# A change to a kernel

A Trainium2 kernel in Tile for eight cores. Each change is traced through the code before it is run; then its result is given, and at the end why.

## The inputs

From the reference program:

~~~python
kernel_name = 'mk_adj_ffn_d1_adj_r2_6c1e4a'
~~~

The reference program's inputs, by name, type and shape, before any split over the cores:

~~~text
x: bfloat16 [2048, 512]
adj: bfloat16 [2048, 2048]
L0_gnn_W_seq: bfloat16 [512, 512]
L0_gnn_a1: bfloat16 [32]
L0_gnn_a2: bfloat16 [32]
L0_gnn_W_out: bfloat16 [512, 512]
L0_gnn_b_out: bfloat16 [512]
L0_ffn_g1: bfloat16 [512]
L0_ffn_w_qkv: bfloat16 [512, 1536]
L0_ffn_w_o: bfloat16 [512, 512]
L0_ffn_g2: bfloat16 [512]
L0_ffn_w_router: bfloat16 [512, 8]
L0_ffn_w1: bfloat16 [8, 512, 1024]
L0_ffn_w2: bfloat16 [8, 1024, 512]
~~~

## The kernel

This version passes the check below. Parts that the changes do not touch are left out, as marked.

~~~python
import numpy as np
from concourse import mybir
import concourse.bass as bass
from concourse.masks import make_causal_mask
F32 = mybir.dt.float32
F16 = mybir.dt.float16
BF = mybir.dt.bfloat16
ALU = mybir.AluOpType
ACT = mybir.ActivationFunctionType
AX = mybir.AxisListType
CORES = ("core_a", "core_b", "hbm")
RG = [list(range(8))]
SB = 6.7
ISQ = float(1.0 / np.sqrt(32.0))
MOFF = float(60.0 * np.sqrt(32.0))
LMAX = 1e33
def input_shard_spec():
    return {"x": (CORES, None), "adj": (CORES, None)}
def _rope_tables():
    theta = (10000.0 ** (-2.0 * (np.arange(16, dtype=np.float32) / np.float32(32)))).astype(np.float32)
    fr = np.arange(2048, dtype=np.float32)[None, :] * np.repeat(theta, 2)[:, None]
    c = np.cos(fr).astype(np.float32)
    s = np.sin(fr).astype(np.float32)
    return np.tile(c, (4, 1)), np.tile(s, (4, 1))
def _mk_table():
    mk = np.zeros((128, 8), np.float32)
    for a in range(2):
        for r in range(8):
            mk[64 * a + r, r] = 1.0
        mk[64 * a + 8, :] = -1.0
    return mk
def _sel_tables():
    sm = np.zeros((128, 4, 128), np.float32)
    sh = np.zeros((128, 4, 16), np.float32)
    for g in range(4):
        for q in range(4):
            sm[32 * q:32 * q + 32, g, 64 * (q // 2) + 2 * g + q % 2] = 1.0
            sh[32 * q:32 * q + 32, g, 4 * g + q] = 1.0
    return np.concatenate([sm.reshape(128, 512), sh.reshape(128, 64)], 1).astype(np.float16)
def _rot_table():
    r = np.zeros((128, 128), np.float32)
    for i in range(64):
        r[2 * i + 1, 2 * i] = -1.0
        r[2 * i, 2 * i + 1] = 1.0
    return r.astype(np.float16)
def kernel(tc, ins, outs):
    nc = tc.nc
    I = {k.replace("L0_", ""): v for k, v in ins.items()}
# ... lines 49 to 54 left out
    iot = nc.inline_tensor(np.tile(np.arange(1, 129, dtype=np.float16), (128, 1)), name="iot")
    idt = nc.inline_tensor(np.tile(np.arange(2048, dtype=np.float32), (128, 1)), name="idt")
    tokt = nc.inline_tensor(np.ascontiguousarray(np.arange(2048, dtype=np.float32).reshape(16, 128).T), name="tokt")
    gdr = nc.dram_tensor("gdr", [8, 2048], F32)
# ... lines 59 to 63 left out
    def gate(dma, after):
        tc.add_manual_dep(dma.ins, after.ins.name, mybir.DependencyInfo(mybir.DependencyClass.Sync, mybir.DependencyReason.DATA), reason="pace")
        return dma
    def bc(ap, shape):
        return ap.to_broadcast(shape)
# ... lines 69 to 72 left out
    ):
# ... lines 74 to 77 left out
        PS = {}
        def open_acc(nb, name):
            PS["ctx"] = tc.psum_pool(name=name, bufs=nb)
            PS["pool"] = PS["ctx"].__enter__()
        def close_acc():
            PS["ctx"].__exit__(None, None, None)
        def acc(shape=(128, 512), dt=F32):
            return PS["pool"].tile(list(shape), dt, name="acc")
# ... lines 86 to 88 left out
        xo = pp.tile([128, 2, 512], BF, name="xo")
        nc.sync.dma_start(out=xo[:], in_=I["x"].rearrange("(t p) f -> p t f", p=128))
        wseq = ga.tile([128, 4, 512], BF, name="wseq")
        nc.sync.dma_start(out=wseq[:], in_=I["gnn_W_seq"].rearrange("(k p) f -> p k f", p=128))
        av = ga.tile([128, 2], BF, name="av")
        nc.scalar.dma_start(out=av[:, 0:1], in_=I["gnn_a1"][:].unsqueeze(0).to_broadcast([4, 32]).unsqueeze(2))
        nc.scalar.dma_start(out=av[:, 1:2], in_=I["gnn_a2"][:].unsqueeze(0).to_broadcast([4, 32]).unsqueeze(2))
        sel = ga.tile([128, 576], F16, name="sel")
        nc.scalar.dma_start(out=sel[:], in_=selt[:, :])
        mk = ga.tile([128, 8], F32, name="mk")
        nc.scalar.dma_start(out=mk[:], in_=mkt[:, :])
        adj = ga.tile([128, 2, 2048], BF, name="adj")
        for t in range(2):
            nc.sync.dma_start(out=adj[:, t, :], in_=I["adj"][t * 128:(t + 1) * 128, :])
        ib = pp.tile([128, 128], BF, name="ib")
        i16 = pp.tile([128, 128], F16, name="i16")
        nc.gpsimd.memset(ib[:], 0.0)
        nc.gpsimd.affine_select(out=ib[:], in_=ib[:], compare_op=ALU.not_equal, fill=1.0, base=0, pattern=[[-1, 128]], channel_multiplier=1)
        cm = pp.tile([128, 128], BF, name="cm")
        make_causal_mask(nc, cm[:], mask_val=-1e30)
        onesb = pp.tile([128, 128], BF, name="onesb")
        nc.vector.memset(onesb[:], 1.0)
        um = pp.tile([128, 128], BF, name="um")
        nc.gpsimd.affine_select(out=um[:], in_=onesb[:], compare_op=ALU.is_gt, fill=0.0, base=0, pattern=[[1, 128]], channel_multiplier=-1)
        nhalf = pp.tile([128, 2], F32, name="nhalf")
        nc.vector.memset(nhalf[:], -0.5)
        rot = mq.tile([128, 128], F16, name="rot")
        nc.scalar.dma_start(out=rot[:], in_=rott[:, :])
        ALLE = {mybir.EngineType.PE, mybir.EngineType.Activation, mybir.EngineType.DVE, mybir.EngineType.Pool}
        def layernorm_stats(src_of_t, name, eps):
            mv = pp.tile([128, 2, 2], F32, name=name + "mv")
            for t in range(2):
                s6 = wk.tile([128, 6], F32, name="s6")
                nc.vector.bn_stats(out=s6[:], in_=src_of_t(t))
                nc.vector.bn_aggr(out=mv[:, t, :], in_=s6[:])
            rs = pp.tile([128, 2], F32, name=name + "rs")
            tmp = pp.tile([128, 2], F32, name=name + "tp")
            nc.vector.tensor_scalar(out=tmp[:], in0=mv[:, :, 1], scalar1=eps, scalar2=None, op0=ALU.add)
            nc.gpsimd.tensor_tensor(out=rs[:], in0=tmp[:], in1=nhalf[:], op=ALU.pow)
            return mv, rs
        def transpose_to(dst, src16):
            for t in range(2):
                pt = acc((128, 4, 128), F16)
                for k in range(4):
                    nc.tensor.transpose(pt[:, k, :], src16[:, t, k * 128:(k + 1) * 128], i16[:])
                if t == 0:
                    nc.vector.tensor_copy(dst[:, :, 0:128], pt[:])
                else:
                    nc.scalar.copy(dst[:, :, 128:256], pt[:])
        QK = mh.tile([128, 8, 2, 256], F16, name="QK")
        va1 = mh.tile([128, 16, 2, 33], F16, name="va1")
        a1m = ga.tile([128, 4, 128], F16, name="a1m")
        a2m = ga.tile([128, 4, 128], F16, name="a2m")
        a2h = ga.tile([128, 4, 16], F16, name="a2h")
        avf = ga.tile([128, 2], F32, name="avf")
        gr = ga.tile([128, 8, 256], F16, name="gr")
        gr_o = ga.tile([128, 256], F16, name="gr_o")
        ev_o = ga.tile([128, 2, 534], F16, name="ev_o")
        evh_o = ev_o[:, :, 0:528].rearrange("p t (h d) -> p t h d", h=16)
        evt = [ga.tile([128, 8, 534], F16, name="ev%d" % t) for t in range(2)]
        ev = [e[:, :, 0:528].rearrange("p r (h d) -> p r h d", h=16) for e in evt]
        xn = ga.tile([128, 2, 512], F16, name="xn")
        xnT = ga.tile([128, 4, 256], F16, name="xnT")
        seqT = ga.tile([128, 4, 256], F16, name="seqT")
        sc = ga.tile([128, 2, 256], F32, name="sc")
        sej = ga.tile([128, 2, 16], F32, name="sej")
        ej = ga.tile([128, 2, 16], F32, name="ej")
        cexp = ga.tile([128, 256], F16, name="cexp")
        fx = ga.tile([128, 1], F32, name="fx")
        deg = ga.tile([128, 2], F32, name="deg")
        am = ga.tile([128, 16, 256], F16, name="am")
        cal = ga.tile([128, 6, 256], F16, name="cal")
        selb = ga.tile([128, 2, 128], F16, name="selb")
        cB = ga.tile([128, 4, 256], F16, name="cB")
        V, A, G, T = nc.vector, nc.scalar, nc.gpsimd, nc.tensor
        with tc.manual_schedule(engines=ALLE):
# ... lines 165 to 184 left out
            pv_ = [pz.tile([128, 512], F32, name="z") for _ in range(2)]
            for k in range(4):
                T.matmul(pv_[0][:], lhsT=xnT[:, k, 0:128], rhs=wseq[:, k, :], start=(k == 0), stop=(k == 3))
            pss = pz.tile([128, 2, 256], F32, name="z")
# ... lines 189 to 194 left out
            pss1 = pz.tile([128, 256], F32, name="z")
# ... lines 196 to 208 left out
            f2 = ga.tile([128, 2], F32, name="f2")
# ... lines 210 to 222 left out
        with tc.manual_schedule(engines=ALLE - {mybir.EngineType.Pool}):
# ... lines 224 to 229 left out
            for jt in range(0, 16, 2):
                pt = (acc if jt % 4 else lambda sh, dt: pz.tile(list(sh), dt, name="z"))((128, 4, 128), BF)
# ... lines 232 to 247 left out
        fr = ga.tile([128, 1], F32, name="fr")
        nc.vector.tensor_reduce(out=fr[:], in_=evt[1][:, :, 532:533], axis=AX.XY, op=ALU.max)
        frb = ga.tile([128, 1], BF, name="frb")
        nc.vector.tensor_copy(frb[:], fr[:])
        psf = pz.tile([128, 1], F32, name="z")
        nc.tensor.matmul(psf[:], lhsT=onesb[:], rhs=frb[:], start=True, stop=True)
        gfl = ga.tile([128, 1], mybir.dt.int32, name="gfl")
# ... lines 255 to 258 left out
        LAG = 5
        first = []
        order = list(range(0, 16, 2)) + list(range(1, 16, 2))
        gsc = ga.tile([128, 2, 8, 4], F32, name="gsc")
        with tc.manual_schedule(engines={mybir.EngineType.PE, mybir.EngineType.Activation, mybir.EngineType.DVE, mybir.EngineType.Pool}):
            pend, later = [], []
            def pv(idx, jt, g, halves):
                R, t0 = jt // 2, jt % 2
                for a in range(2):
                    for b in range(2):
                        h = 4 * g + 2 * a + b
                        for it in range(2):
                            dst = accA[it][:, h, :] if g < 3 else accB[:, it, h - 12, :]
                            nc.tensor.matmul(dst, lhsT=halves[a][:, b, it * 128:(it + 1) * 128], rhs=ev[t0][:, R, h, :],
                                             start=(idx == 0 and h == 12 and it == 0), stop=(idx == 15), skip_group_check=True)
            for n in range(64 + LAG):
                if n < 64:
# ... lines 276 to 278 left out
                    if g == 0:
# ... lines 280 to 284 left out
                        quad = ga.tile([128, 2, 2, 256], F16, name="rm", bufs=LAG + 3)
                        q1 = ga.tile([128, 4, 256], F16, name="r1", bufs=4)
                    todo, later = later, []
                    if g < 3:
                        zs = [pz.tile([128, 2, 256], F32, name="z") for _ in range(2)]
# ... lines 290 to 293 left out
                        rm = ga.tile([128, 2, 2, 256], F16, name="rm", bufs=LAG + 3)
                        r1 = ga.tile([128, 4, 256], F16, name="r1", bufs=4)
# ... lines 296 to 319 left out
        wout = ga.tile([128, 4, 512], BF, name="wout")
        gate(nc.sync.dma_start(out=wout[:], in_=I["gnn_W_out"].rearrange("(k p) f -> p k f", p=128)), first[0])
        bout = ga.tile([1, 512], BF, name="bout")
        gate(nc.sync.dma_start(out=bout[:], in_=I["gnn_b_out"][:].unsqueeze(0)), first[0])
        g1T = mq.tile([128, 4], BF, name="g1T")
        gate(nc.sync.dma_start(out=g1T[:], in_=I["ffn_g1"].rearrange("(k p) -> p k", p=128)), first[0])
        g2b = pp.tile([128, 512], BF, name="g2b")
        gate(nc.sync.dma_start(out=g2b[:], in_=I["ffn_g2"][:].unsqueeze(0).to_broadcast([128, 512])), first[0])
        ct = mq.tile([128, 256], F32, name="ct")
        gate(nc.sync.dma_start(out=ct[:], in_=tabc[:, bass.ds(pid * 256, 256)]), first[0])
        st = mq.tile([128, 256], F32, name="st")
        gate(nc.sync.dma_start(out=st[:], in_=tabs[:, bass.ds(pid * 256, 256)]), first[0])
        wqk = mq.tile([128, 4, 8, 2, 2, 32], BF, name="wqk")
# ... lines 333 to 338 left out
        wv = mq.tile([128, 4, 512], BF, name="wv")
        gate(nc.sync.dma_start(out=wv[:], in_=I["ffn_w_qkv"][:, 1024:1536].rearrange("(k p) f -> p k f", p=128)), first[0])
        wo = pp.tile([128, 4, 512], BF, name="wo")
        gate(nc.sync.dma_start(out=wo[:], in_=I["ffn_w_o"].rearrange("(k p) f -> p k f", p=128)), first[0])
        iota1 = pp.tile([128, 128], F16, name="iota1")
# ... lines 344 to 346 left out
        wr = pp.tile([128, 4, 8], BF, name="wr")
        gate(nc.sync.dma_start(out=wr[:], in_=I["ffn_w_router"].rearrange("(k p) f -> p k f", p=128)), first[0])
        hid = ga.tile([128, 2, 512], F16, name="hid")
        rec = ga.tile([128, 2, 16], F32, name="rec")
        with tc.manual_schedule(engines=ALLE):
# ... lines 352 to 357 left out
            junk = pz.tile([128, 512], F32, name="z")
            for _ in range(7):
                T.matmul(junk[:, 0:384], lhsT=i16[:], rhs=hid[:, 0, 0:384], start=True, stop=True)
        with tc.If(gv > 0):
            i32 = ga.tile([128, 128], F32, name="i32")
            nc.vector.tensor_copy(i32[:], ib[:])
            a2r = ga.tile([128, 32], BF, name="a2r")
            nc.sync.dma_start(out=a2r[:], in_=I["gnn_a2"][:].unsqueeze(0).to_broadcast([128, 32]))
            a1h = ga.tile([128, 4, 16], F16, name="a1h")
# ... lines 367 to 371 left out
            s1c = ga.tile([128, 2, 16], F32, name="s1c")
            nc.vector.tensor_copy(s1c[:], s1p[:])
            vr = ga.tile([128, 8, 2, 33], F16, name="vr")
            re = ga.tile([128, 8, 2, 1], F32, name="re")
            vh = ga.tile([128, 8, 2, 32], F16, name="vh")
            pr_ = ga.tile([128, 16, 32], F32, name="ft")
            s2h = ga.tile([128, 16], F32, name="s2h")
            s2w = ga.tile([128, 4, 128], F32, name="s2w")
            s1h = ga.tile([128, 1], F32, name="s1h")
            fm = ga.tile([128, 8], F32, name="fm")
            z_ = ga.tile([128, 512], F32, name="fz")
            t_ = ga.tile([128, 512], F32, name="fy")
            p_ = ga.tile([128, 512], F16, name="fp")
            pT = ga.tile([128, 4, 128], F16, name="fpT")
            zb = pz.tile([128, 512], F32, name="z")
            pt_ = acc((128, 4, 128), F16)
            po = acc((128, 32))
            with tc.For_i(0, 16) as h:
# ... lines 390 to 395 left out
                for it in range(2):
                    V.tensor_copy(s1h[:], s1c[:, it, bass.ds(h, 1)])
                    def score(ch):
                        V.tensor_copy(s2w[:], s2h[:, 4 * ch:4 * ch + 4].unsqueeze(2).to_broadcast([128, 4, 128]))
                        for q in range(4):
                            T.matmul(zb[:, q * 128:(q + 1) * 128], lhsT=s2w[:, q, :], rhs=i32[:], start=True, stop=True)
                        A.activation(z_[:], zb[:], ACT.Identity, bias=s1h[:])
                        V.scalar_tensor_tensor(out=z_[:], in0=z_[:], scalar=0.2, in1=z_[:], op0=ALU.mult, op1=ALU.max)
                        V.tensor_scalar(out=t_[:], in0=adj[:, it, ch * 512:(ch + 1) * 512], scalar1=-1.0, scalar2=65500.0, op0=ALU.add, op1=ALU.mult)
                        V.tensor_tensor(out=z_[:], in0=z_[:], in1=t_[:], op=ALU.add)
                    for ch in range(4):
                        score(ch)
                        V.tensor_reduce(out=fm[:, ch:ch + 1], in_=z_[:], axis=AX.X, op=ALU.max)
                    V.tensor_reduce(out=fm[:, 4:5], in_=fm[:, 0:4], axis=AX.X, op=ALU.max)
                    V.tensor_scalar(out=fm[:, 5:6], in0=fm[:, 4:5], scalar1=-1.0, scalar2=None, op0=ALU.mult)
                    for ch in range(4):
# ... lines 412 to 416 left out
                        for q in range(4):
                            jt = 4 * ch + q
                            T.matmul(po[:], lhsT=pT[:, q, :], rhs=vh[:, jt // 2, jt % 2, :], start=(jt == 0), stop=(jt == 15))
                    V.tensor_reduce(out=fm[:, 6:7], in_=fm[:, 0:4], axis=AX.X, op=ALU.add)
                    V.reciprocal(fm[:, 7:8], fm[:, 6:7])
                    V.tensor_scalar(out=hid[:, it, bass.ds(h * 32, 32)], in0=po[:], scalar1=fm[:, 7:8], scalar2=None, op0=ALU.mult)
        hidT = ga.tile([128, 4, 256], F16, name="hidT")
        x1 = pp.tile([128, 2, 512], F32, name="x1")
        u = pp.tile([128, 2, 512], F32, name="u")
        n1t = mq.tile([128, 2, 512], F16, name="n1t")
        n1T = mq.tile([128, 4, 256], F16, name="n1T")
        v_o = mq.tile([128, 8, 2, 64], F16, name="v_o")
        qk_o = mq.tile([128, 8, 256], F16, name="qk_o")
        mv2 = pp.tile([128, 2, 2], F32, name="mv2")
        w2_ = pp.tile([128, 2], F32, name="w2_")
        va2 = pp.tile([128, 2], F32, name="va2")
        rs2 = pp.tile([128, 2], F32, name="rs2")
        with tc.manual_schedule(engines=ALLE):
            pw = [pz.tile([128, 512], F32, name="z") for _ in range(2)]
            for t in range(2):
                T.matmul(pw[t][:], lhsT=onesb[0:1, :], rhs=bout[:], start=True, stop=False)
            for t in range(2):
                pt = acc((128, 4, 128), F16)
                for k in range(4):
                    T.transpose(pt[:, k, :], hid[:, t, k * 128:(k + 1) * 128], i16[:])
                if t == 0:
                    V.tensor_copy(hidT[:, :, 0:128], pt[:])
                else:
                    A.copy(hidT[:, :, 128:256], pt[:])
            for t in range(2):
                for k in range(4):
                    T.matmul(pw[t][:], lhsT=hidT[:, k, t * 128:(t + 1) * 128], rhs=wout[:, k, :], start=False, stop=(k == 3))
            junk = pz.tile([128, 512], F32, name="z")
            for _ in range(11):
                T.matmul(junk[:], lhsT=ib[:], rhs=wout[:, 0, :], start=True, stop=True)
            rr = [wk.tile([128, 512], F32, name="fb") for _ in range(2)]
            for t in range(2):
                A.activation(rr[t][:], pw[t][:], ACT.Relu, scale=-1.0)
                A.activation(rr[t][:], rr[t][:], ACT.Exp, scale=-1.0)
            def x1a(t):
                V.scalar_tensor_tensor(out=x1[:, t, :], in0=pw[t][:], scalar=0.0, in1=xo[:, t, :], op0=ALU.max, op1=ALU.add)
            def x1b(t):
                V.scalar_tensor_tensor(out=x1[:, t, :], in0=x1[:, t, :], scalar=-1.0, in1=rr[t][:], op0=ALU.add, op1=ALU.add)
            def stats(t):
                s6 = wk.tile([128, 6], F32, name="s6")
                V.bn_stats(out=s6[:], in_=x1[:, t, :])
                V.bn_aggr(out=mv2[:, t, :], in_=s6[:])
                V.tensor_scalar(out=w2_[:, t:t + 1], in0=mv2[:, t, 1:2], scalar1=1.0 + 1e-6, scalar2=1e-11, op0=ALU.mult, op1=ALU.add)
                G.tensor_tensor(out=w2_[:, t:t + 1], in0=w2_[:, t:t + 1], in1=nhalf[:, t:t + 1], op=ALU.pow)
            def n1(t):
                V.tensor_scalar(out=n1t[:, t, :], in0=x1[:, t, :], scalar1=mv2[:, t, 0:1], scalar2=w2_[:, t:t + 1], op0=ALU.subtract, op1=ALU.mult)
                pt = acc((128, 4, 128), F16)
                for k in range(4):
                    T.transpose(pt[:, k, :], n1t[:, t, k * 128:(k + 1) * 128], i16[:])
                return pt
            def n1e(t, pt):
                V.tensor_tensor(out=n1T[:, :, t * 128:(t + 1) * 128], in0=pt[:], in1=g1T[:].unsqueeze(2).to_broadcast([128, 4, 128]), op=ALU.mult)
            def qk(t, h):
                pq_ = acc((128, 4, 128))
                for s_ in range(4):
                    for k in range(4):
                        T.matmul(pq_[:, s_, :], lhsT=wqk[:, k, 4 * h + s_].rearrange("d h a p -> d (h a p)"), rhs=n1T[:, k, t * 128:(t + 1) * 128], start=(k == 0), stop=(k == 3))
                return t, h, pq_
            def ropeab(t, h, pq_):
                ab = ga.tile([128, 2, 2, 256], F16, name="rm", bufs=LAG + 3)[:].rearrange("p a b f -> p a (b f)").rearrange("p a (s f) -> p a s f", s=4)
                for a, tab in enumerate((ct, st)):
                    V.tensor_tensor(out=ab[:, a], in0=pq_[:], in1=tab[:, t * 128:(t + 1) * 128].unsqueeze(1).to_broadcast([128, 4, 128]), op=ALU.mult)
                return t, h, ab
            def rope(t, h, ab):
                pr = pz.tile([128, 4, 128], F32, name="z")
                for a, m in enumerate((i16, rot)):
                    T.matmul(pr[:].rearrange("p s f -> p (s f)"), lhsT=m[:], rhs=ab[:, a].rearrange("p s f -> p (s f)"), start=(a == 0), stop=(a == 1))
                A.copy(qk_o[:, 4 * h:4 * h + 4, t * 128:(t + 1) * 128], pr[:])
            def vmm(t):
                pvv = pz.tile([128, 512], F32, name="z")
                for k in range(4):
                    T.matmul(pvv[:], lhsT=n1T[:, k, t * 128:(t + 1) * 128], rhs=wv[:, k, :], start=(k == 0), stop=(k == 3))
                A.copy(v_o[:, :, t, :], pvv[:].rearrange("p (s f) -> p s f", s=8))
            x1a(0)
            x1a(1)
# ... lines 497 to 518 left out
            junk = pz.tile([128, 512], F32, name="z")
            for _ in range(9):
                T.matmul(junk[:], lhsT=ib[:], rhs=wv[:, 0, :], start=True, stop=True)
        gactx.__exit__(None, None, None)
        zctx.__exit__(None, None, None)
        close_acc()
        va = mh.tile([128, 8, 2, 64], F16, name="va")
        with tc.collective(replica_groups=RG, shared_outs=[QK[0:32], QK[64:96], va[:]], sems=1) as cc:
# ... lines 527 to 532 left out
            cc.wait_inc(sm, n, acquire=[QK[0:32], QK[64:96], va[:]])
        nc.vector.tensor_scalar(out=va2[:], in0=mv2[:, :, 1], scalar1=1e-5, scalar2=None, op0=ALU.add)
        nc.gpsimd.tensor_tensor(out=rs2[:], in0=va2[:], in1=nhalf[:], op=ALU.pow)
        for t in range(2):
            nc.gpsimd.tensor_scalar(out=u[:, t, :], in0=x1[:, t, :], scalar1=mv2[:, t, 0:1], scalar2=rs2[:, t:t + 1], op0=ALU.subtract, op1=ALU.mult)
        after_a2a = nc.scalar.copy(va1[:, :, :, 0:32], va[:].rearrange("p r t (h d) -> p (r t) h d", h=2))
        mqctx.__exit__(None, None, None)
        mwctx = tc.sbuf_pool(name="mw", bufs=1)
        mw = mwctx.__enter__()
        w1s, w2s = {}, {}
        def wtile():
            return mw.tile([128, 4096], BF, name="w", bufs=12)
        def ld_w1(e):
            w = wtile()
            d = nc.sync.dma_start(out=w[:].rearrange("p (k f) -> p k f", k=4), in_=I["ffn_w1"][e].rearrange("(k p) f -> p k f", p=128))
            return w[:].rearrange("p (k f) -> p k f", k=4), d
        def ld_w2(e):
            w = wtile()
            d = nc.sync.dma_start(out=w[:].rearrange("p (k f) -> p k f", k=8), in_=I["ffn_w2"][e].rearrange("(k p) f -> p k f", p=128))
            return w[:].rearrange("p (k f) -> p k f", k=8), d
        def next_load(after=None):
            if not wseq_:
                return
            kind, e = wseq_.pop(0)
            w, d = (ld_w1 if kind == 1 else ld_w2)(e)
            (w1s if kind == 1 else w2s)[e] = w
            if after is not None:
                gate(d, after)
# ... lines 561 to 572 left out
        mxp = mh.tile([128, 8, 2, 2], F32, name="mxp")
        nmx = mh.tile([128, 8, 2, 2], F16, name="nmx")
        yo = mh.tile([128, 16, 64], F16, name="yo")
        lall = mh.tile([128, 8, 2, 2, 1], F32, name="lall")
        mfl = mh.tile([128, 2], F32, name="mfl")
        mfb = mh.tile([128, 1], BF, name="mfb")
        mfi = mh.tile([1, 1], mybir.dt.int32, name="mfi")
        ya = yp.tile([128, 2, 2, 2, 33], F32, name="ya")
        def max_unit(it):
            c = it // 2
            q0 = (it % 2) * 128
            k0, k1 = (0, it + 1) if it < 2 else (max(it - 3, 0), it)
            bw = (k1 - k0) * 128
            zz = [pm2.tile([128, 512], F32, name="mz") for _ in range(2)]
            b = k0
            while b < k1:
                nb = 1 if b % 2 or b + 1 == k1 else 2
                for hh in range(2):
                    hp = 64 * hh
                    nc.tensor.matmul(zz[hh][:, (b - k0) * 128:(b - k0 + nb) * 128], lhsT=QK[hp:hp + 64, c, 0, q0:q0 + 128],
                                     rhs=QK[hp:hp + 64, b // 2, 1, (b % 2) * 128:(b % 2 + nb) * 128], start=(b == k0), stop=True, skip_group_check=(b > k0))
                b += nb
            if it < 2:
                for hh in range(2):
                    nc.tensor.matmul(zz[hh][:, bw - 128:bw], lhsT=ib[:], rhs=cm[:], start=False, stop=True, skip_group_check=True)
            for hh in range(2):
                nc.vector.tensor_reduce(out=mxp[:, c, hh, it % 2:it % 2 + 1], in_=zz[hh][:, 0:bw], axis=AX.X, op=ALU.max)
        def fin_a(c):
            nc.vector.tensor_scalar(out=mxp[:, c], in0=mxp[:, c], scalar1=64000.0, scalar2=None, op0=ALU.min)
            nc.vector.tensor_scalar(out=nmx[:, c], in0=mxp[:, c], scalar1=-1.0, scalar2=-MOFF, op0=ALU.mult, op1=ALU.add)
        def fin_b(c, eng):
            pm = pm2.tile([128, 512], F32, name="mz")
            for hh in range(2):
                dst = 32 + 64 * hh
                for i2 in range(2):
                    nc.tensor.matmul(pm[dst:dst + 1, i2 * 128:(i2 + 1) * 128], lhsT=nmx[:, c, hh, i2:i2 + 1], rhs=i16[:], start=True, stop=True, skip_group_check=True)
            for hh in range(2):
                dst = 32 + 64 * hh
                eng(QK[dst:dst + 1, c, 0, :], pm[dst:dst + 1, 0:256])
        pend = []
        def pv_unit(c, jp, p):
            for d in range(2):
                jt = 2 * jp + d
                for i2 in range(2):
                    if jp == c and d > i2:
                        continue
                    for hh in range(2):
                        nc.tensor.matmul(ya[:, c % 2, i2, hh, :], lhsT=p[:, hh, d * 256 + i2 * 128:d * 256 + i2 * 128 + 128], rhs=va1[:, jt, hh, :],
                                         start=(jt == 0 and i2 == 0 and hh == 0), stop=(jt == 2 * c + i2), skip_group_check=True)
        def norm(c):
            nc.vector.tensor_copy(lall[:, c], ya[:, c % 2, :, :, 32:33])
            rp = wk.tile([128, 2, 2, 1], F32, name="rp", bufs=3)
            nc.vector.reciprocal(rp[:], lall[:, c])
            nc.vector.tensor_tensor(out=yo[:, 2 * c:2 * c + 2, :].rearrange("p i (h d) -> p i h d", h=2), in0=ya[:, c % 2, :, :, 0:32],
                                    in1=rp[:].to_broadcast([128, 2, 2, 32]), op=ALU.mult)
        def flags():
            nc.vector.tensor_reduce(out=mfl[:, 0:1], in_=lall[:, 1:8].rearrange("p c i h o -> p (c i h o)"), axis=AX.X, op=ALU.max)
            nc.vector.tensor_scalar(out=mfb[:], in0=mfl[:, 0:1], scalar1=LMAX, scalar2=None, op0=ALU.is_gt)
        def flags_b():
            pf_ = pm2.tile([128, 512], F32, name="mz")
            nc.tensor.matmul(pf_[0:1, 0:1], lhsT=mfb[:], rhs=onesb[:, 0:1], start=True, stop=True)
            nc.vector.tensor_copy(mfi[:], pf_[0:1, 0:1])
        def exp_unit(c, jp):
            z = acc((128, 2, 512))
            dg = jp == c
            for d in range(2):
                w0 = 128 if dg and d else 0
                for hh in range(2):
                    hp = 64 * hh
                    nc.tensor.matmul(z[:, hh, d * 256 + w0:d * 256 + 256], lhsT=QK[hp:hp + 64, jp, 1, d * 128:d * 128 + 128], rhs=QK[hp:hp + 64, c, 0, w0:256],
                                     start=(d == 0), stop=True, skip_group_check=True)
            p = wk.tile([128, 2, 512], BF, name="pexp", bufs=4)
            if dg:
                for w0 in (0, 384):
                    for hh in range(2):
                        nc.tensor.matmul(z[:, hh, w0:w0 + 128], lhsT=cm[:], rhs=ib[:], start=False, stop=True, skip_group_check=True)
                nc.scalar.activation(p[:, :, 0:256], z[:, :, 0:256], ACT.Exp, scale=ISQ)
                nc.scalar.activation(p[:, :, 384:512], z[:, :, 384:512], ACT.Exp, scale=ISQ)
            else:
                nc.scalar.activation(p[:], z[:], ACT.Exp, scale=ISQ)
            pend.append((c, jp, p))
        with tc.manual_schedule(engines={mybir.EngineType.PE, mybir.EngineType.Activation, mybir.EngineType.DVE}):
            order = (7, 6, 5, 4, 3, 2, 1, 0)
            def warm(n, cols=512):
                j = acc((128, 2, 512))
                for _ in range(n):
                    nc.tensor.matmul(j[:, 0, 0:cols], lhsT=ib[:], rhs=wo[:, 0, 0:cols], start=True, stop=True)
            toks = []
            for i, c in enumerate(order[1:]):
# ... lines 662 to 666 left out
            fin_a(7)
            fin_b(7, nc.scalar.copy)
            warm(2)
            def pv():
                c, jp, p = pend.pop(0)
                pv_unit(c, jp, p)
                if jp == c:
                    norm(c)
                    if c == 1:
                        flags()
            for k, (c, jp) in enumerate(eu):
# ... lines 678 to 680 left out
                while toks and toks[0][0] <= k:
                    _, f, a = toks.pop(0)
                    if f:
                        f(a)
                        if a % 2:
                            fin_a(a // 2)
                    else:
                        fin_b(a, nc.vector.tensor_copy)
            while pend:
# ... lines 690 to 692 left out
        with tc.If(mv > 0):
            qc = wk.tile([128, 2, 512], BF, name="pexp", bufs=4)
            qcf = qc[:, 0, 0:256].bitcast(F16)
            ix = wk.tile([128, 512], F32, name="fa")
            zf = wk.tile([128, 512], F32, name="fb")
            own2 = wk.tile([128, 2], F32, name="gs_")
            fm4 = wk.tile([128, 8], F32, name="e8")
            pq = wk.tile([128, 2, 512], BF, name="pexp", bufs=4)
            pqf = pq[:, 0].bitcast(F16)
            pqT = wk.tile([128, 2, 512], BF, name="pexp", bufs=4)
            pqTf = pqT[:, 0].bitcast(F16).rearrange("p (q f) -> p q f", q=4)
            zp = pm2.tile([128, 512], F32, name="mz")
            tp_ = pm2.tile([128, 4, 128], F16, name="mz")
            op_ = pm2.tile([128, 512], F32, name="mz")
            yov = yo[:].rearrange("p (c q) f -> p c q f", q=2)
            with tc.For_i(0, 8) as c:
                V.tensor_copy(qcf, QK[:, bass.ds(c, 1), 0, :].rearrange("p c f -> p (c f)"))
                nc.sync.dma_start(out=own2[:], in_=tokt[:, bass.ds(c * 2, 2)])
                for q in range(2):
                    for hh in range(2):
                        hp = 64 * hh
                        def mscore(ch):
                            T.matmul(zp[:], lhsT=qcf[hp:hp + 32, q * 128:(q + 1) * 128], rhs=QK[hp:hp + 32, 2 * ch:2 * ch + 2, 1, :], start=True, stop=True)
                            nc.sync.dma_start(out=ix[:], in_=idt[:, ch * 512:(ch + 1) * 512])
                            V.tensor_scalar(out=zf[:], in0=ix[:], scalar1=own2[:, q:q + 1], scalar2=-1e30, op0=ALU.is_gt, op1=ALU.mult)
                            V.tensor_tensor(out=zf[:], in0=zp[:], in1=zf[:], op=ALU.add)
                        for ch in range(4):
                            mscore(ch)
                            V.tensor_reduce(out=fm4[:, ch:ch + 1], in_=zf[:], axis=AX.X, op=ALU.max)
                        V.tensor_reduce(out=fm4[:, 4:5], in_=fm4[:, 0:4], axis=AX.X, op=ALU.max)
                        V.tensor_scalar(out=fm4[:, 5:6], in0=fm4[:, 4:5], scalar1=-ISQ, scalar2=None, op0=ALU.mult)
                        for ch in range(4):
# ... lines 725 to 729 left out
                            for w in range(4):
                                jt = 4 * ch + w
                                T.matmul(op_[:, 0:32], lhsT=pqTf[:, w, :], rhs=va1[:, jt, hh, 0:32], start=(jt == 0), stop=(jt == 15))
                        V.tensor_reduce(out=fm4[:, 6:7], in_=fm4[:, 0:4], axis=AX.X, op=ALU.add)
                        V.reciprocal(fm4[:, 7:8], fm4[:, 6:7])
                        V.tensor_scalar(out=yov[:, bass.ds(c, 1), q, hh * 32:(hh + 1) * 32].rearrange("p c f -> p (c f)"), in0=op_[:, 0:32], scalar1=fm4[:, 7:8], scalar2=None, op0=ALU.mult)
# ... lines 736 to 739 left out
        ym = pp.tile([128, 2, 8, 64], F16, name="ym")
# ... lines 741 to 744 left out
        ymT = pp.tile([128, 4, 256], F16, name="ymT")
        x2 = pp.tile([128, 2, 512], F32, name="x2")
        ss = pp.tile([128, 2], F32, name="ss")
        r2 = pp.tile([128, 2], F32, name="r2")
        n2t = pp.tile([128, 2, 512], F16, name="n2t")
        base = pp.tile([128, 2, 512], F32, name="base")
        n2T = pp.tile([128, 4, 256], F16, name="n2T")
        gt = pp.tile([128, 2, 8], F32, name="gt")
        m8 = pp.tile([128, 2, 8], F32, name="m8")
        nm = pp.tile([128, 2], F32, name="nm")
        se = pp.tile([128, 2], F32, name="se")
        sel16 = pp.tile([128, 2, 8], BF, name="sel16")
        pos1 = pp.tile([128, 2, 8], F16, name="pos1")
        lmx = pp.tile([128, 1], F32, name="lmx")
        S = mw.tile([128, 2, 8, 128], F16, name="S", bufs=1)
        xeT = mw.tile([128, 4, 8, 128], F16, name="xeT", bufs=1)
        def dummy(n, cols=512):
            j = acc()
            for _ in range(n):
                T.matmul(j[:, 0:cols], lhsT=ib[:], rhs=wo[:, 0, 0:cols], start=True, stop=True)
        with tc.manual_schedule(engines=ALLE):
            pts = []
            for t in range(2):
                pt = acc((128, 4, 128), F16)
                for k in range(4):
                    T.transpose(pt[:, k, :], ym[:, t, 2 * k:2 * k + 2, :].rearrange("p r f -> p (r f)"), i16[:])
                (V.tensor_copy if t == 0 else A.copy)(ymT[:, :, t * 128:(t + 1) * 128], pt[:])
            psx = [acc() for _ in range(2)]
            for t in range(2):
                for k in range(4):
                    T.matmul(psx[t][:], lhsT=ymT[:, k, t * 128:(t + 1) * 128], rhs=wo[:, k, :], start=(k == 0), stop=(k == 3))
            dummy(8)
            def resid(t):
                V.tensor_tensor(out=x2[:, t, :], in0=psx[t][:], in1=u[:, t, :], op=ALU.add)
                sq = wk.tile([128, 512], F32, name="fa")
                A.activation(sq[:], x2[:, t, :], ACT.Square, accum_out=ss[:, t:t + 1])
            def rms(t):
                V.tensor_scalar(out=ss[:, t:t + 1], in0=ss[:, t:t + 1], scalar1=1.0 / 512.0, scalar2=1e-6, op0=ALU.mult, op1=ALU.add)
                G.tensor_tensor(out=r2[:, t:t + 1], in0=ss[:, t:t + 1], in1=nhalf[:, t:t + 1], op=ALU.pow)
            def norm2(t):
                V.scalar_tensor_tensor(out=n2t[:, t, :], in0=x2[:, t, :], scalar=r2[:, t:t + 1], in1=g2b[:], op0=ALU.mult, op1=ALU.mult)
                pt = acc((128, 4, 128), F16)
                for k in range(4):
                    T.transpose(pt[:, k, :], n2t[:, t, k * 128:(k + 1) * 128], i16[:])
                A.copy(n2T[:, :, t * 128:(t + 1) * 128], pt[:])
                psl = acc((128, 8))
                for k in range(4):
                    T.matmul(psl[:], lhsT=n2T[:, k, t * 128:(t + 1) * 128], rhs=wr[:, k, :], start=(k == 0), stop=(k == 3))
                return psl
            def top2(t, psl):
                V.max(out=m8[:, t, :], in_=psl[:])
                V.tensor_scalar(out=sel16[:, t, :], in0=psl[:], scalar1=m8[:, t, 1:2], scalar2=None, op0=ALU.is_ge)
            def onehot(t, pos):
                V.scalar_tensor_tensor(out=pos1[:, t, :], in0=pos[:, 0, :], scalar=1.0, in1=sel16[:, t, :], op0=ALU.add, op1=ALU.mult)
            def spart(eng, t, eg):
                eng.tensor_tensor(out=S[:, t, 4 * eg:4 * eg + 4, :], in0=pos1[:, t, 4 * eg:4 * eg + 4].unsqueeze(2).to_broadcast([128, 4, 128]),
                                  in1=iota1[:].unsqueeze(1).to_broadcast([128, 4, 128]), op=ALU.is_equal)
            def gate_t(t, psl):
                V.tensor_scalar(out=nm[:, t:t + 1], in0=m8[:, t, 0:1], scalar1=-1.0, scalar2=None, op0=ALU.mult)
                e8 = wk.tile([128, 8], F32, name="e8")
                A.activation(e8[:], psl[:], ACT.Exp, bias=nm[:, t:t + 1], accum_out=se[:, t:t + 1])
                return e8
            resid(0)
            resid(1)
            rms(0)
            rms(1)
            psl0 = norm2(0)
            psl1 = norm2(1)
            top2(0, psl0)
            pos0 = acc((128, 1, 8))
            T.matmul(pos0[:, 0, :], lhsT=um[:], rhs=sel16[:, 0, :], start=True, stop=True)
            e80 = gate_t(0, psl0)
            onehot(0, pos0)
            spart(V, 0, 0)
            top2(1, psl1)
            posb = acc((128, 2, 8))
            T.matmul(posb[:, 0, :], lhsT=onesb[:], rhs=sel16[:, 0, :], start=True, stop=False)
            T.matmul(posb[:, 0, :], lhsT=um[:], rhs=sel16[:, 1, :], start=False, stop=True)
            T.matmul(posb[:, 1, :], lhsT=onesb[:], rhs=sel16[:, 0, :], start=True, stop=False, skip_group_check=True)
            T.matmul(posb[:, 1, :], lhsT=onesb[:], rhs=sel16[:, 1, :], start=False, stop=True, skip_group_check=True)
            e81 = gate_t(1, psl1)
            onehot(1, posb)
            spart(V, 1, 0)
            spart(V, 0, 1)
            spart(V, 1, 1)
            dummy(5, 256)
            pg = {}
            for eg in range(2):
                for t in range(2):
                    for k in range(4):
                        if t == 0:
                            pg[k] = acc()
                        T.matmul(pg[k][:], lhsT=n2t[:, t, k * 128:(k + 1) * 128], rhs=S[:, t, 4 * eg:4 * eg + 4, :].rearrange("p e f -> p (e f)"), start=(t == 0), stop=(t == 1))
                for k in range(4):
                    dst = xeT[:, k, 4 * eg:4 * eg + 4, :].rearrange("p e f -> p (e f)")
                    if k % 2:
                        V.tensor_copy(dst, pg[k][:])
                    else:
                        A.copy(dst, pg[k][:])
            for t, (psl, e8) in enumerate(((psl0, e80), (psl1, e81))):
                V.scalar_tensor_tensor(out=gt[:, t, :], in0=sel16[:, t, :], scalar=1.0, in1=e8[:], op0=ALU.mult, op1=ALU.mult)
            V.reciprocal(se[:], se[:])
            for t in range(2):
                V.tensor_scalar(out=gt[:, t, :], in0=gt[:, t, :], scalar1=se[:, t:t + 1], scalar2=None, op0=ALU.mult)
            V.tensor_reduce(out=lmx[:], in_=posb[:, 1, :], axis=AX.X, op=ALU.max)
        for t in range(2):
            nc.gpsimd.tensor_tensor(out=base[:, t, :], in0=x2[:, t, :], in1=x1[:, t, :], op=ALU.add)
        gall = pp.tile([128, 8, 16], F32, name="gall")
        with tc.collective(replica_groups=RG, shared_outs=[gall[:]], sems=1) as cc:
            (sm,) = cc.sems
            n = cc.remote_dma_broadcast_einops(gall[:], gt[:].rearrange("p t e -> p (t e)"), remote_sem=sm, repeat="R p f -> S p R f")
            cc.wait_inc(sm, n, acquire=[gall[:]])
        sgl = pp.tile([128, 128], BF, name="sgl")
        nc.vector.tensor_scalar(out=sgl[:], in0=gall[:].rearrange("p r f -> p (r f)"), scalar1=0.0, scalar2=None, op0=ALU.is_gt)
        cps = acc((128, 128))
        nc.tensor.matmul(cps[:], lhsT=onesb[:], rhs=sgl[:], start=True, stop=True)
        tot = pp.tile([128, 8], F32, name="tot")
        nc.vector.tensor_reduce(out=tot[:], in_=cps[:].rearrange("p (r e) -> p e r", e=8), axis=AX.X, op=ALU.add)
        fl = pp.tile([128, 3], F32, name="fl")
        fli = pp.tile([128, 3], mybir.dt.int32, name="fli")
        nc.vector.tensor_reduce(out=fl[:, 0:1], in_=tot[:], axis=AX.X, op=ALU.max)
        nc.vector.tensor_scalar(out=fl[:, 1:2], in0=fl[:, 0:1], scalar1=640.5, scalar2=None, op0=ALU.is_gt)
        nc.vector.tensor_scalar(out=fl[:, 2:3], in0=lmx[:], scalar1=128.5, scalar2=None, op0=ALU.is_gt)
        nc.vector.tensor_tensor(out=fl[:, 0:1], in0=fl[:, 1:2], in1=fl[:, 2:3], op=ALU.max)
        nc.vector.tensor_copy(fli[:], fl[:])
        ye = mw.tile([128, 8, 512], BF, name="ye", bufs=1)
        hTs = {}
        def mm1(e):
            hT = mw.tile([128, 8, 128], BF, name="hT", bufs=3)
            hTs[e] = hT
            for f2 in range(2):
                ps = acc((128, 4, 128))
                for ff in range(4):
                    f = 4 * f2 + ff
                    for k in range(4):
                        nc.tensor.matmul(ps[:, ff, :], lhsT=w1s[e][:, k, f * 128:(f + 1) * 128], rhs=xeT[:, k, e, :], start=(k == 0), stop=(k == 3))
                if f2 % 2:
                    nc.vector.tensor_scalar(out=hT[:, 4 * f2:4 * f2 + 4, :], in0=ps[:], scalar1=0.0, scalar2=None, op0=ALU.max)
                else:
                    nc.scalar.activation(hT[:, 4 * f2:4 * f2 + 4, :], ps[:], ACT.Relu)
            next_load()
        def mm2(e):
            ps = acc()
            for f in range(8):
                nc.tensor.matmul(ps[:], lhsT=hTs[e][:, f, :], rhs=w2s[e][:, f, :], start=(f == 0), stop=(f == 7))
            if e % 2:
                nc.vector.tensor_copy(ye[:, e, :], ps[:])
            else:
                nc.scalar.copy(ye[:, e, :], ps[:])
            next_load()
        for e in range(9):
            if e < 8:
                mm1(e)
            if e:
                mm2(e - 1)
        anyv = nc.values_load(fli[0:1, 0:1])
        capv = nc.values_load(fli[0:1, 1:2])
        ovfv = nc.values_load(fli[0:1, 2:3])
        with tc.If(anyv > 0):
            with tc.If(capv > 0):
                own = pp.tile([128, 2], F32, name="own")
                nc.sync.dma_start(out=own[:], in_=tokt[:, bass.ds(pid * 2, 2)])
                for R in range(8):
                    for t in range(2):
                        nc.sync.dma_start(out=gdr[:, R * 256 + t * 128:R * 256 + t * 128 + 128].rearrange("e p -> p e"), in_=gall[:, R, t * 8:(t + 1) * 8])
                rank = pp.tile([128, 2, 8], F32, name="rank")
                ix = wk.tile([128, 512], F32, name="fa")
                gb = wk.tile([128, 512], F32, name="fb")
                lw = mw.tile([128, 512], F32, name="fc", bufs=1)
                r1_ = wk.tile([128, 1], F32, name="r1_")
                gs_ = wk.tile([128, 2], F32, name="gs_")
                ra = wk.tile([128, 2], F32, name="ra")
                with tc.For_i(0, 8) as e:
                    V.tensor_copy(gs_[:], gt[:, :, bass.ds(e, 1)].rearrange("p t e -> p (t e)"))
                    V.memset(ra[:], 0.0)
                    for q in range(4):
                        nc.sync.dma_start(out=ix[:], in_=idt[:, q * 512:(q + 1) * 512])
                        nc.sync.dma_start(out=gb[:], in_=gdr[bass.ds(e, 1), q * 512:(q + 1) * 512].to_broadcast([128, 512]))
                        for t in range(2):
                            V.tensor_scalar(out=lw[:], in0=ix[:], scalar1=own[:, t:t + 1], scalar2=None, op0=ALU.is_lt)
                            V.scalar_tensor_tensor(out=lw[:], in0=gb[:], scalar=gs_[:, t:t + 1], in1=lw[:], op0=ALU.is_equal, op1=ALU.mult)
                            V.scalar_tensor_tensor(out=lw[:], in0=gb[:], scalar=gs_[:, t:t + 1], in1=lw[:], op0=ALU.is_gt, op1=ALU.add)
                            V.tensor_reduce(out=r1_[:], in_=lw[:], axis=AX.X, op=ALU.add)
                            V.tensor_tensor(out=ra[:, t:t + 1], in0=ra[:, t:t + 1], in1=r1_[:], op=ALU.add)
                    V.tensor_copy(rank[:, :, bass.ds(e, 1)].rearrange("p t e -> p (t e)"), ra[:])
                nc.vector.scalar_tensor_tensor(out=gt[:], in0=rank[:], scalar=639.5, in1=gt[:], op0=ALU.is_lt, op1=ALU.mult)
            with tc.If(ovfv > 0):
# ... lines 932 to 935 left out
                hT = mw.tile([128, 8, 128], BF, name="hT", bufs=3)
                gs2 = wk.tile([128, 2], F32, name="gs_")
# ... lines 938 to 941 left out
                with tc.For_i(0, 8) as e:
# ... lines 943 to 945 left out
                    for t in range(2):
                        for f2 in range(2):
                            for ff in range(4):
                                f = 4 * f2 + ff
                                for k in range(4):
                                    T.matmul(psd[f2][:, ff, :], lhsT=w1v[:, k, f * 128:(f + 1) * 128], rhs=n2T[:, k, t * 128:(t + 1) * 128], start=(k == 0), stop=(k == 3))
                            A.activation(hT[:, 4 * f2:4 * f2 + 4, :], psd[f2][:], ACT.Relu)
                        for f in range(8):
                            T.matmul(pso[:], lhsT=hT[:, f, :], rhs=w2v[:, f, :], start=(f == 0), stop=(f == 7))
                        V.scalar_tensor_tensor(out=base[:, t, :], in0=pso[:], scalar=gs2[:, t:t + 1], in1=base[:, t, :], op0=ALU.mult, op1=ALU.add)
                nc.vector.memset(gt[:], 0.0)
        g16 = pp.tile([128, 2, 8], F16, name="g16")
        nc.vector.tensor_copy(g16[:], gt[:])
        SgT = mw.tile([128, 2, 8, 128], F16, name="SgT", bufs=1)
        oa = [wtile()[:].rearrange("p (r f) -> p r f", r=8) for _ in range(2)]
        ob = pp.tile([128, 2, 512], BF, name="ob")
        for t in range(2):
            sg = mw.tile([128, 8, 128], F16, name="sg", bufs=2)
            nc.vector.tensor_tensor(out=sg[:], in0=S[:, t], in1=g16[:, t, :].unsqueeze(2).to_broadcast([128, 8, 128]), op=ALU.mult)
            pt = acc((128, 8, 128), F16)
            for e in range(8):
                nc.tensor.transpose(pt[:, e, :], sg[:, e, :], i16[:])
            if t:
                nc.vector.tensor_copy(SgT[:, t], pt[:])
            else:
                nc.scalar.copy(SgT[:, t], pt[:])
        with tc.collective(replica_groups=RG, shared_outs=[oa[0], oa[1]], sems=2) as cc:
            ns = []
            for t in range(2):
                ps = acc()
                for e in range(8):
                    nc.tensor.matmul(ps[:], lhsT=SgT[:, t, e, :], rhs=ye[:, e, :], start=(e == 0), stop=(e == 7))
                nc.vector.tensor_tensor(out=ob[:, t, :], in0=ps[:], in1=base[:, t, :], op=ALU.add)
                ns.append(cc.remote_dma_broadcast_einops(oa[t], ob[:, t, :], remote_sem=cc.sems[t], repeat="R p f -> S p R f"))
            for t in range(2):
                cc.wait_inc(cc.sems[t], ns[t], acquire=[oa[t]])
        for t in range(2):
            for h in range(2):
                (nc.sync if h % 2 else nc.scalar).dma_start(
                    out=out.rearrange("(r t p) f -> t p r f", t=2, p=128)[t, :, 4 * h:4 * h + 4], in_=oa[t][:, 4 * h:4 * h + 4])
        close_acc()
        mwctx.__exit__(None, None, None)
~~~

## The check

Each version is built for the chip and then run in the instruction-level simulator with its race detector on. The run must end, and the outputs must be finite and agree with the reference within bounds. A version can fail by a data race, a semaphore race, a deadlock, NaN or inf, wrong values, a read of memory that it has not written, or a refusal by the build. The simulator fills memory that was never written with NaN and refuses most reads of bytes that still belong to an earlier tile. Tile gives a tile its slot at its first write; tiles of one tag take their slots in the order in which the code first writes them, while other ready work may be reordered; a deadlock over slots is found when the kernel is built.

## Change 1, to the kernel above

~~~diff
--- before.py
+++ after.py
@@ -763,7 +763,7 @@
             for _ in range(n):
                 T.matmul(j[:, 0:cols], lhsT=ib[:], rhs=wo[:, 0, 0:cols], start=True, stop=True)
         with tc.manual_schedule(engines=ALLE):
-            pts = []
+            dummy(11)
             for t in range(2):
                 pt = acc((128, 4, 128), F16)
                 for k in range(4):
@@ -786,7 +786,8 @@
                 pt = acc((128, 4, 128), F16)
                 for k in range(4):
                     T.transpose(pt[:, k, :], n2t[:, t, k * 128:(k + 1) * 128], i16[:])
-                A.copy(n2T[:, :, t * 128:(t + 1) * 128], pt[:])
+                (V.tensor_copy if t else A.copy)(n2T[:, :, t * 128:(t + 1) * 128], pt[:])
+            def logits(t):
                 psl = acc((128, 8))
                 for k in range(4):
                     T.matmul(psl[:], lhsT=n2T[:, k, t * 128:(t + 1) * 128], rhs=wr[:, k, :], start=(k == 0), stop=(k == 3))
@@ -808,15 +809,17 @@
             resid(1)
             rms(0)
             rms(1)
-            psl0 = norm2(0)
-            psl1 = norm2(1)
+            norm2(0)
+            norm2(1)
+            psl0 = logits(0)
             top2(0, psl0)
             pos0 = acc((128, 1, 8))
             T.matmul(pos0[:, 0, :], lhsT=um[:], rhs=sel16[:, 0, :], start=True, stop=True)
+            psl1 = logits(1)
             e80 = gate_t(0, psl0)
+            top2(1, psl1)
             onehot(0, pos0)
             spart(V, 0, 0)
-            top2(1, psl1)
             posb = acc((128, 2, 8))
             T.matmul(posb[:, 0, :], lhsT=onesb[:], rhs=sel16[:, 0, :], start=True, stop=False)
             T.matmul(posb[:, 0, :], lhsT=um[:], rhs=sel16[:, 1, :], start=False, stop=True)
@@ -826,7 +829,7 @@
             onehot(1, posb)
             spart(V, 1, 0)
             spart(V, 0, 1)
-            spart(V, 1, 1)
+            spart(G, 1, 1)
             dummy(5, 256)
             pg = {}
             for eg in range(2):
@@ -846,27 +849,14 @@
             V.reciprocal(se[:], se[:])
             for t in range(2):
                 V.tensor_scalar(out=gt[:, t, :], in0=gt[:, t, :], scalar1=se[:, t:t + 1], scalar2=None, op0=ALU.mult)
+            for t in range(2):
+                G.tensor_tensor(out=base[:, t, :], in0=x2[:, t, :], in1=x1[:, t, :], op=ALU.add)
             V.tensor_reduce(out=lmx[:], in_=posb[:, 1, :], axis=AX.X, op=ALU.max)
-        for t in range(2):
-            nc.gpsimd.tensor_tensor(out=base[:, t, :], in0=x2[:, t, :], in1=x1[:, t, :], op=ALU.add)
         gall = pp.tile([128, 8, 16], F32, name="gall")
         with tc.collective(replica_groups=RG, shared_outs=[gall[:]], sems=1) as cc:
             (sm,) = cc.sems
             n = cc.remote_dma_broadcast_einops(gall[:], gt[:].rearrange("p t e -> p (t e)"), remote_sem=sm, repeat="R p f -> S p R f")
             cc.wait_inc(sm, n, acquire=[gall[:]])
-        sgl = pp.tile([128, 128], BF, name="sgl")
-        nc.vector.tensor_scalar(out=sgl[:], in0=gall[:].rearrange("p r f -> p (r f)"), scalar1=0.0, scalar2=None, op0=ALU.is_gt)
-        cps = acc((128, 128))
-        nc.tensor.matmul(cps[:], lhsT=onesb[:], rhs=sgl[:], start=True, stop=True)
-        tot = pp.tile([128, 8], F32, name="tot")
-        nc.vector.tensor_reduce(out=tot[:], in_=cps[:].rearrange("p (r e) -> p e r", e=8), axis=AX.X, op=ALU.add)
-        fl = pp.tile([128, 3], F32, name="fl")
-        fli = pp.tile([128, 3], mybir.dt.int32, name="fli")
-        nc.vector.tensor_reduce(out=fl[:, 0:1], in_=tot[:], axis=AX.X, op=ALU.max)
-        nc.vector.tensor_scalar(out=fl[:, 1:2], in0=fl[:, 0:1], scalar1=640.5, scalar2=None, op0=ALU.is_gt)
-        nc.vector.tensor_scalar(out=fl[:, 2:3], in0=lmx[:], scalar1=128.5, scalar2=None, op0=ALU.is_gt)
-        nc.vector.tensor_tensor(out=fl[:, 0:1], in0=fl[:, 1:2], in1=fl[:, 2:3], op=ALU.max)
-        nc.vector.tensor_copy(fli[:], fl[:])
         ye = mw.tile([128, 8, 512], BF, name="ye", bufs=1)
         hTs = {}
         def mm1(e):
@@ -897,6 +887,21 @@
                 mm1(e)
             if e:
                 mm2(e - 1)
+            if e != 1:
+                continue
+            sgl = pp.tile([128, 128], BF, name="sgl")
+            nc.vector.tensor_scalar(out=sgl[:], in0=gall[:].rearrange("p r f -> p (r f)"), scalar1=0.0, scalar2=None, op0=ALU.is_gt)
+            cps = acc((128, 128))
+            nc.tensor.matmul(cps[:], lhsT=onesb[:], rhs=sgl[:], start=True, stop=True)
+            tot = pp.tile([128, 8], F32, name="tot")
+            nc.vector.tensor_reduce(out=tot[:], in_=cps[:].rearrange("p (r e) -> p e r", e=8), axis=AX.X, op=ALU.add)
+            fl = pp.tile([128, 3], F32, name="fl")
+            fli = pp.tile([128, 3], mybir.dt.int32, name="fli")
+            nc.vector.tensor_reduce(out=fl[:, 0:1], in_=tot[:], axis=AX.X, op=ALU.max)
+            nc.vector.tensor_scalar(out=fl[:, 1:2], in0=fl[:, 0:1], scalar1=640.5, scalar2=None, op0=ALU.is_gt)
+            nc.vector.tensor_scalar(out=fl[:, 2:3], in0=lmx[:], scalar1=128.5, scalar2=None, op0=ALU.is_gt)
+            nc.vector.tensor_tensor(out=fl[:, 0:1], in0=fl[:, 1:2], in1=fl[:, 2:3], op=ALU.max)
+            nc.vector.tensor_copy(fli[:], fl[:])
         anyv = nc.values_load(fli[0:1, 0:1])
         capv = nc.values_load(fli[0:1, 1:2])
         ovfv = nc.values_load(fli[0:1, 2:3])
~~~

### Trace

1. The diff, in order.
   - `pts = []` becomes `dummy(11)`: one `acc` tile and eleven PE matmuls over `ib` and `wo`.
   - `norm2` is split. The `n2T` copy for t=1 moves from ScalarE to VectorE, and the router matmuls move into `logits(t)`.
   - Calls are reordered: both `norm2` first, `logits(1)` after the `pos0` matmul, `top2(1)` before `onehot(0)`.
   - `spart(V, 1, 1)` becomes `spart(G, 1, 1)`, writing `S[:, 1, 4:8, :]`.
   - The `base` adds move inside the manual schedule, before the `lmx` reduce.
   - The block `sgl` to `fli` moves into the expert loop at e == 1.

2. `dummy(11)`. Does anything still use `pts`? The manual block is printed whole, and no line in it appends to or reads `pts`. The new matmuls write `j[:, 0:512]`, 2048 bytes, exactly one bank, each with start and stop set. `ib` was written at the top, and `wo` arrived by its gated load; the later `dummy(8)` reads both too. Nothing reads `j`, so unused results do no harm.

3. Does the extra `acc` tile break slot order? The `acc` sequence is now j, pt, pt, psx0, psx1, j, pt, pt, psl0, pos0, psl1, posb, j, pg 0-3, pg 0-3. The leading j is released after its own matmuls, which wait on nothing later in the block. From `posb` on, the distances equal the old ones: j, four `pg`, four `pg`. `posb` is held until `lmx`, as before. Ahead of it, old psl0, psl1, pos0, posb were live together; now psl0, pos0, psl1, posb are, again four. The pool's opening with its buffer count is left out, but the peak does not grow, so no new slot cycle appears.

4. `norm2` and `logits`. After the split, `norm2(t)` makes `pt`, transposes and copies, and returns None; its results are no longer assigned. `logits(t)` contains `psl = acc((128, 8))`, the four matmuls and the old `return psl`, so `psl0` and `psl1` are tiles. `(V.tensor_copy if t else A.copy)` reads fp16 PSUM and writes fp16 SBUF. The Trainium skill's PSUM page allows VectorE reads of any dtype at element alignment, and the narrow-write warning concerns PSUM outputs, not this one. The two copies fill columns 0:128 and 128:256 of `n2T`, disjoint and both before their `logits`.

5. Is there a cycle between engines in the new order? The queues in program order are as follows.
   - PE: transposes 0, transposes 1, logits 0, pos0, logits 1, posb (four matmuls), dummy, pg.
   - V: n2t 0, n2t 1, copy n2T t=1, max/sel16 t=0, nm 0, max/sel16 t=1, onehot 0, spart(0,0), nm 1, onehot 1, spart(1,0), spart(0,1).
   - A: copy n2T t=0, e80, e81.
   - G: pow 0, pow 1, S part, base 0, base 1.

   The V copy waits for transposes 1, which wait for n2t 1, earlier on V. `top2(0)` waits for logits 0, which waits for A's first copy. `pos0` waits for `sel16[:, 0]`. Logits 1 then waits for the V copy, already before `top2(0)`. `top2(1)` waits for logits 1, which sits behind `pos0`, whose only V input is `top2(0)`. V's `onehot(0)` reads `pos0`, finished by then. Each wait points backward; the graph has no cycle.

6. `posb` values. Its matmuls read `sel16[:, 0]` and `sel16[:, 1]`; `top2(1)` is printed before them, so both are written. Group 0 closes before group 1 starts with `start=True`. That start clears written bits in the bank, but group 0 takes no further matmul, so its data stays. `pos0` and `psl1` are separate live tiles in separate banks. V in `top2(1)` and A in `e81` both read `psl1`; A also needs `nm[:, 1:2]`, issued on V after both `psl1` reads. For t=0, `nm` likewise follows `top2(0)`. Bank sharing stays ordered by data as well as by Tile's tracking.

7. `spart(G, 1, 1)`. Operands: `pos1[:, 1, 4:8]` fp16, `iota1` fp16, output `S` fp16, all SBUF, so the rule against GpSimd in PSUM is not touched. All start at partition 0 with broadcasts in free dimensions. `is_equal` on GpSimd `tensor_tensor`: the Trainium skill does not list compare operations for it; `affine_select` with `not_equal` runs there, a different instruction. Pool is in `ALLE` here. `pos1[:, 1]` comes from `onehot(1)` on V, a tracked cross-engine dependency. First consumer: pg with eg=1, t=1, on PE; it reads all of `S[:, 1, 4:8, :]`, which is this write. For eg=0 PE reads parts written by V. Later `sg` on V reads `S[:, t]`, tracked too. Positions up to 128 are exact in fp16, and larger ones cannot equal an iota value of 1..128 after rounding, so the engine's own arithmetic does not alter the one-hot result.

8. `base`. It reads `x2`, written by `resid` on V, and `x1`, written long before; output fp32 SBUF. The first write is now inside the block, on G after its S part. Those two Pool instructions share no bytes, so the stale-read hazard between Q7 cores does not apply. `base` is next read by the overflow branch and by `ob`, both later. V's `lmx` does not wait on G's `base` adds. The same instruction with the same operands ran on the same engine earlier; only its place moved.

9. The moved flag block. Run the loop: e=0 does mm1(0), then `continue`. e=1 does mm1(1), mm2(0), then the block. e=2..8 `continue` after their matmuls; e=8 does mm2(7). So `fli` is written exactly once, before `values_load`. `sgl` reads `gall` after `cc.wait_inc(..., acquire=[gall[:]])`, still earlier in program order. `lmx` is written in the manual block. Could PE stall forever at the `cps` matmul? It waits for `gall`, whose broadcast takes only `gt`, produced before any mm1, so no core must finish experts first to send. The `cps` acc tile is released by the `tot` reduce, which waits on nothing after it. `hT` has three buffers and mm1/mm2 order is unchanged; `next_load` calls keep their order. The block makes no name that mm1 or mm2 reads.

10. Weighing. Slots, queues, values, writers and collective all close. The riskiest new access is GpSimd writing `S[:, 1, 4:8, :]`, closed for ordering by the tracked PE read in the eg=1 `pg` matmul; the remaining doubt is whether the builder takes `is_equal` in fp16 on that engine. A pass is forecast.

Verdict before the run: it passes the check (chance of passing: 83 in 100).

### Result

The version was refused by the build.

~~~text
AssertionError: tensor_tensor on nc.gpsimd: is_equal with in0 dt.float16, in1 dt.float16 and out dt.float16 has no Pool-engine datapath: with a floating-point out the Pool engine runs only pow, or add, subtract and mult on floating-point inputs (neuron-cc: NCC_IBIR766 "the Pool engine only supports pow/add/subtract/mult for float TensorTensor", or NCC_IXCG966 / NCC_IXCG083 when in0 is a 32- or 64-bit integer); use nc.vector.tensor_tensor
~~~

## Trying a fix

Steps 7 and 10 left this open: whether the builder takes `is_equal` in fp16 on GpSimd. The message settles it: with float16 `out`, Pool runs only pow, add, subtract and mult, so `spart(G, 1, 1)` cannot be built. The repair can supply an engine with that `tensor_tensor` compare, VectorE, as the other three `spart` calls have.

~~~diff
--- before.py
+++ after.py
@@ -830,5 +830,5 @@
             spart(V, 1, 0)
             spart(V, 0, 1)
-            spart(G, 1, 1)
+            spart(V, 1, 1)
             dummy(5, 256)
             pg = {}
~~~

The compare returns to VectorE, where the passing version ran it with the same operands. It reads `pos1[:, 1]`, written earlier on that queue, and PE still needs it only for the second `eg` round, so no backward wait arises. The other Pool calls in this block are `pow` and a float32 `add`, both allowed. The remaining risk is a slot or order fault in the moved `logits` or flag block, which the refusal may have hidden; the trace found none. Chance of passing: 88 in 100.

The patched version passed the check.

The run confirms that the build takes the compare on VectorE and that the rest of the change holds, including the moved `logits`, `base` and flag block; the patched version was not run on a chip. The patch cures the fault for the check. It gives up one part of the change, the overlap of that quarter of `S` on Pool with the VectorE parts. No other printed `tensor_tensor` on Pool needs mending.

## Why change 1 failed

The rule comes from the build's message: a Pool `tensor_tensor` is judged by its operation together with its dtypes, and for a floating-point output a comparison is outside the permitted operations. No ordering, slot or semaphore is involved. Before the change all four `spart` calls passed `V`, so the one-hot comparison never reached Pool.

On a chip. The build refuses this version, so no program exists and nothing reaches a chip.

The trace in hindsight. Step 7 went wrong. It raised the exact question of `is_equal` on GpSimd, then closed on dependencies and on fp16 exactness, so legality on the engine was assumed. Step 10 kept it only as "the remaining doubt".

The kernel before the change gave a warning. Every printed `tensor_tensor` on Pool uses `ALU.pow` or `ALU.add`, while each printed comparison outside `affine_select`, such as `is_gt`, `is_ge` and `is_lt`, is issued on VectorE. `affine_select`, printed on Pool with `not_equal` and with `is_gt`, is a different instruction, as the step itself noted, and supports nothing here. This pattern does not prove the rule, but it left the new combination without any support.

The remark that "Pool is in `ALLE`" shows only that the schedule fixes the order of Pool's instructions. The other reviewed places did not fail: the patched version keeps them all and passed.

To carry over. When a change moves a `tensor_tensor` to GpSimd, check the operation together with its input and output dtypes: with a floating-point output, the message admits only pow, or add, subtract and mult on floating-point inputs, so a comparison such as `is_equal` is refused.
